# A change to a kernel

A Trainium2 kernel in raw Bass. Each change is traced through the code before it is run; then its result is given, and at the end why.

## The inputs

From the reference program:

~~~python
kernel_name = 'mk_decoder_postln_d1_seqx_r8_68d850'
~~~

The reference program's inputs, by name, type and shape:

~~~text
x: float32 [64, 64, 128]
ctx_768: float32 [64, 64, 96]
L0_attn_g1: float32 [128]
L0_attn_Wq: float32 [1024, 128]
L0_attn_Wkv: float32 [128, 128]
L0_attn_Wout: float32 [128, 1024]
L0_attn_g2: float32 [128]
L0_xattn_Wq: float32 [128, 1024]
L0_xattn_Wk: float32 [96, 1024]
L0_xattn_Wv: float32 [96, 1024]
L0_xattn_Wo: float32 [1024, 128]
L0_xattn_bo: float32 [128]
L0_ffn_Wr: float32 [8, 128]
L0_ffn_br: float32 [8]
L0_ffn_Wl1: float32 [8, 128, 512]
L0_ffn_bl1: float32 [8, 512]
L0_ffn_Wl2: float32 [8, 256, 128]
L0_ffn_bl2: float32 [8, 128]
L0_ffn_biases_N: float32 [8]
~~~

## The kernel

This version passes the check below. Parts that the changes do not touch are left out, as marked.

~~~python
from contextlib import ExitStack
import concourse.bass as bass
from concourse import mybir
F32 = mybir.dt.float32
F32R = mybir.dt.float32r
BF16 = mybir.dt.bfloat16
U32 = mybir.dt.uint32
ALU = mybir.AluOpType
ACT = mybir.ActivationFunctionType
AX = mybir.AxisListType
P = 128
D = 128
SEQ = 64
PB = P // SEQ
HEADS = 16
DH = 64
NBLK = HEADS * DH // P
# ... lines 18 to 20 left out
def later(t, n):
    return t >= n if isinstance(t, int) else True
def decoder(nc, x, ctxT, g1, wqT, wkvT, woutT, g2, xwq, xwk, xwv, xwo, bo, wrT, br, wl1, bl1, wl2, bl2, bN, out, xbuf, zbuf):
    TOK = x.shape[0]
    T = TOK // P
# ... lines 26 to 30 left out
    G = T // GT
    GN = GT * P
    W = NBLK * P
# ... lines 34 to 41 left out
    ROW = D + 2
    XB = 12
# ... lines 44 to 46 left out
    with ctx:
        def sb(name, shape, dt=F32):
            return ctx.enter_context(nc.sbuf_tensor(name, shape, dt))
        def sem(name):
            return ctx.enter_context(nc.semaphore(name))
        bank = [ctx.enter_context(nc.psum_tensor(f"bank{i}", [P, 512], F32)) for i in range(8)]
        ident = sb("ident", [P, P])
        ident_b = sb("ident_b", [P, P], BF16)
        causal = sb("causal", [P, HEADS // 2, SEQ], BF16)
# ... lines 56 to 60 left out
        g2_sb = sb("g2_sb", [P, D])
        bo_sb = sb("bo_sb", [P, D])
# ... lines 63 to 70 left out
        OT = arena[:, 2 * W:3 * W].rearrange("p (a q) -> p a q", a=NBLK)
# ... lines 72 to 75 left out
        xwo_sb = sb("xwo_sb", [P, NBLK, D])
        xwo_swap = sb("xwo_swap", [P, NBLK, D])
# ... lines 78 to 82 left out
        wl2_sb = sb("wl2_sb", [P, NE, NH, D])
        b2_all = sb("b2_all", [P, NE, D])
        y_sum = sb("y_sum", [P, 2, D])
        X = sb("X", [P, T, D])
# ... lines 87 to 90 left out
        xn = sb("xn", [P, 2, D])
        xs = sb("xs", [P, 2, D])
        yS = sb("yS", [P, D])
        yg = sb("yg", [P, D])
# ... lines 95 to 97 left out
        ssq = sb("ssq", [P, HEADS + 1])
        rq = sb("rq", [P, HEADS + 1])
        rinv = sb("rinv", [P, HEADS + 1])
        kn = sb("kn", [P, PB, DH])
        QT = sb("QT", [P, 2, NBLK, P])
        kT = sb("kT", [P, 2, P])
        KT = sb("KT", [P, 2, NBLK, P])
        VBD = sb("VBD", [P, 2, PB, NBLK, P])
        PR = sb("PR", [P, 2, W])
        PT = sb("PT", [P, W])
        L = sb("L", [P, HEADS])
        rL = sb("rL", [P, 2, HEADS])
        mx = sb("mx", [P, HEADS])
        st2 = sb("st2", [P, 6])
        mv2 = sb("mv2", [P, 2])
# ... lines 113 to 119 stand in the diff
        rs3 = sb("rs3", [P, 1])
        cT = sb("cT", [CD, 2, P])
        cT_hi, cT_lo = sb("cT_hi", [CD, 2, P], F32R), sb("cT_lo", [CD, 2, P], F32R)
        xg = sb("xg", [P, K2, GT, ROW])
        blank = sb("blank", [P, ROW], U32)
        fT = sb("fT", [P, GT, P])
        iota8 = sb("iota8", [P, NE])
        tri_b, ones_b = sb("tri_b", [P, P], BF16), sb("ones_b", [P, P], BF16)
        topi = sb("topi", [P, GT, 8], U32)
        topf = sb("topf", [P, GT, 8])
        sc = sb("sc", [P, GT, NE])
        scb = sb("scb", [P, GT, NE])
        top = sb("top", [P, GT, 8])
        smax = sb("smax", [P, GT])
        sh = sb("sh", [P, GT, NE])
# ... lines 135 to 138 left out
        before = sb("before", [P, G + 1, NE], BF16)
# ... lines 140 to 189 left out
        for src, rows, hi, lo in ((xwq, P, xwq_hi, xwq_lo), (xwk, CD, xwk_hi, xwk_lo), (xwv, CD, xwv_hi, xwv_lo)):
            for c in range(2):
                cs = slice(c * HW, (c + 1) * HW)
                slices.append((src[:, cs], rows, hi[:, cs], lo[:, cs]))
# ... lines 194 to 196 left out
        a = {n: sem("a_" + n) for n in (
            "stats", "rstd", "xn", "xT_ps", "xT", "xhi", "xlo", "kv", "q", "sq", "vS", "v0", "v1", "ssq", "pow",
            "cap", "qn", "kn", "knT", "kT", "qT_ps", "qT", "s", "exp", "sum", "norm", "pT_ps", "pT",
            "o", "oT", "y", "yS", "y1", "yrstd", "yn", "yr", "z1", "zrstd", "x1")}
        b = {n: sem("b_" + n) for n in (
            "ctx", "chi", "clo", "xs", "xb", "xT_ps", "xhi", "xlo", "q", "qT",
            "k", "kT0", "kT1", "kT2", "kT3", "v", "v0", "v1", "v2", "v3", "s", "max", "sub", "exp", "norm", "sum",
            "pT_ps", "pT", "o", "oT0", "oT1", "y", "r", "rb", "z1", "zrstd", "x2")}
# ... lines 205 to 207 left out
        hs = {n: sem("h_" + n) for n in (
            "x0", "x1", "x2", "x3", "w0", "w1", "w2", "w3", "T1", "xT", "L1", "b1_now", "silu", "gT",
            "L2", "y_sum", "yb", "put0", "put1", "put2", "put3", "put4", "put5", "put6", "put7", "b1")}
        o = {n: sem("o_" + n) for n in (
            "z0", "z1", "z2", "z3", "z4", "z5", "z6", "z7", "sum", "stats", "mean", "var", "rstd", "nb", "yo", "out")}
        SUM_BANK = (1, 4, 5, 0, 2, 3, 6, 7)
        def pipeline(eng, body, first, last):
            for i in range(first):
                body(i, i % 2)
            with eng.Fori(first // 2, T // 2 - 1) as j:
                body(2 * j, 0)
                body(2 * j + 1, 1)
            for i in range(T - 2, last + 1):
                body(i, i % 2)
        A_FIRST = 8
        CROSS_END = T + 3
# ... lines 224 to 234 stand in the diff
            return GT * g + 6
        def scores_at(g):
            return GT * g + 7
        def places_at(g):
            return GT * g + 8
        def due(i, at):
            return next((g for g in range(G - 1) if at(g) == i), None)
        def tiles_in_turn(cross, slot_tile, meanwhile):
            for i in range(T):
                cross(i, i % 2)
            if not meanwhile:
                slot_tile(-2, -2 % JB)
                slot_tile(-1, -1 % JB)
            cross(T, T % 2)
            slot_tile(0, 0)
# ... lines 250 to 260 left out
        def numbers(eng_type, table, most, t, known):
            n = min(EB, J - t)
            _, values = nc.values_load_multi_w_load_instructions(
                table[0:1, t:t + n], engines=[eng_type], min_val=0, max_val=most,
                skip_runtime_bounds_check_because="an expert is a count of NE - 1 bounds, a row a block within the buckets")
# ... lines 266 to 285 left out
        def b_k(copy, eng, t, c):
            eng.wait_ge(b["k"], 2 * t + c + 1)
            if later(t, 1):
                eng.wait_ge(b["s"], 2 * t)
            copy(KT[:, :, 2 * c:2 * c + 2, :], bank[CHUNK_BANK[c]][:, :].rearrange("d (a p q) -> d p a q", a=2, p=2))\
                .then_inc(b[f"kT{c}"], 1)
        def b_v(copy, eng, t, c):
            p, h = c // 2, c % 2
            eng.wait_ge(b["v"], 2 * t + c + 1)
            if later(t + p, 2):
                eng.wait_ge(b["o"], 2 * (t + p - 1))
            for n in range(PB):
                v = copy(VBD[h * SEQ:(h + 1) * SEQ, p, n, :, 0:DH],
                         bank[CHUNK_BANK[c]][n * SEQ:(n + 1) * SEQ, :].rearrange("k (a d) -> k a d", a=NBLK))
            v.then_inc(b[f"v{c}"], 1)
        def b_oT(copy, eng, t, h):
            eng.wait_ge(b["o"], 2 * t + h + 1)
            if later(t, 1):
                eng.wait_ge(b["y"], 2 * t)
            copy(OT[:, :, h * SEQ:(h + 1) * SEQ], bank[4 + h][:, :].rearrange("d (a q) -> d a q", a=NBLK))\
                .then_inc(b[f"oT{h}"], 1)
        def has(t):
            return 0 <= t < T if isinstance(t, int) else True
        def stage_of(fn, i, p, back):
            t = i - back
            if isinstance(t, int) and not 0 <= t < T:
                return
            fn(t, (p - back) % 2)
        @block.sync
        def _(sp):
            x_v = x.rearrange("(t p) d -> p t d", p=P)
            sp.dma_start(X[:, 0:4, :], x_v[:, 0:4, :]).then_inc(x_first, 16)
# ... lines 318 to 320 left out
            for n, (src, rows, _, _) in enumerate(slices):
# ... lines 322 to 324 left out
                if n == 1:
                    sp.dma_start(wout_sb[:, :, :], woutT).then_inc(w_out, 16)
                    sp.dma_start(g2_sb[:, :], g2.partition_broadcast(P)).then_inc(w_out, 16)
                    sp.dma_start(X[:, 4:T, :], x_v[:, 4:T, :]).then_inc(x_rest, 16)
# ... lines 329 to 333 left out
            def load_rows(t, q):
# ... lines 335 to 344 left out
                sp.dma_start(xin[:, t % XB, :], xbuf[bass.ds(first_row[t], P), :]).then_inc(hs[f"x{q}"], 16)
            def load_weights(t, q):
                if later(t, JB):
                    sp.wait_ge(hs["L1"], t - JB + 1)
                sp.dma_start(w_now[:, q, :], wl1[:, bass.ds(expert[t], 1), :].rearrange("d n h -> d (n h)"))\
# ... lines 350 to 364 left out
            for g in range(G):
                sp.wait_ge(o["yo"], g + 1)
                sp.dma_start(out_v[:, g * GT:(g + 1) * GT, :], X[:, g * GT:(g + 1) * GT, :]).then_inc(o["out"], 16)
            sp.wait_ge(o["out"], 16 * G)
        @block.gpsimd
        def _(pool):
# ... lines 371 to 387 left out
            for h in range(PB):
                pool.wait_ge(consts, 8 + h)
                c = causal[h * SEQ:(h + 1) * SEQ, :, :]
                nc.gpsimd.affine_select(out=c, in_=c, compare_op=ALU.is_ge, fill=FUTURE, base=0,
                                        pattern=[[0, HEADS // 2], [-1, SEQ]], channel_multiplier=1)\
# ... lines 393 to 401 left out
            nc.gpsimd.memset(blank[:, 0:D], 0)
            nc.gpsimd.memset(blank[:, D + 1:ROW], 0)
            nc.gpsimd.memset(blank[:, D:D + 1], NOWHERE).then_inc(consts, 1)
# ... lines 405 to 426 left out
            def weights(t, p):
                pool.wait_ge(a["sum"], 2 * t + 2)
                v = PR[:, p, :].rearrange("q (h k) -> q h k", k=SEQ)
                nc.gpsimd.tensor_tensor(v, v, rL[:, p, :].unsqueeze(2).broadcast_to([P, HEADS, SEQ]), ALU.mult)\
# ... lines 431 to 434 left out
            def z_rstd(t, p):
                pool.wait_ge(a["z1"], 3 * t + 3)
                nc.gpsimd.tensor_tensor(rs3[:, :], ve3[:, :], mhalf[:, 0:1], ALU.pow).then_inc(a["zrstd"], 1)
            def fetch(t, p):
# ... lines 439 to 441 left out
                pool_copy(xs[:, p, :], X[:, bass.ds(t, 1), :].rearrange("q a d -> q (a d)"))\
                  .then_inc(b["xs"], 1)
            def add_bo(t):
# ... lines 445 to 447 left out
                nc.gpsimd.tensor_tensor(X[:, t, :], X[:, t, :], bo_sb[:, :], ALU.add).then_inc(b["xb"], 1)
# ... lines 449 to 460 left out
            def b_weights(t, p):
                pool.wait_ge(b["sum"], 2 * t + 2)
                v = PR[:, p, :].rearrange("q (h k) -> q h k", k=SEQ)
                nc.gpsimd.tensor_tensor(v, v, rL[:, p, :].unsqueeze(2).broadcast_to([P, HEADS, SEQ]), ALU.mult)\
                  .then_inc(b["norm"], 1)
            def cross_tail(t, p):
                pool.wait_ge(b["z1"], 3 * t + 3)
                nc.gpsimd.tensor_tensor(rs3[:, :], ve3[:, :], mhalf[:, 0:1], ALU.pow).then_inc(b["zrstd"], 1)
            def cross(i, p):
                if p == 0 and has(i + 2):
                    fetch(i + 2, 0)
                    fetch(i + 3, 1)
                    add_bo(i + 2)
                    add_bo(i + 3)
                g = (i - GT * 2 - 1) // GT
                sends = {1: (0, 1, 2), 2: (3, 4, 5), 3: (6, 7)}.get(i - GT * 2 - GT * g, ())
                if not 0 <= g < G_A:
# ... lines 478 to 489 stand in the diff
                    send(G - 2, 3)
                if i == 0:
                    body(T + 1, 1)
                    body(T + 2, 0)
                if i == 1:
                    body(T + 3, 1)
                if (g := due(i, places_at)) is not None:
                    route_ids(g)
            def route_ids(g):
                if g >= 1:
                    pool.wait_ge(f[f"sent{(g - 1) % 2}"], 16 * GT * K2 * ((g + 1) // 2))
                if g == 0:
                    pool.wait_ge(w_ids, 16)
                nc.gpsimd.iota(xg[:, :, :, D:D + 1].bitcast(U32), pattern=[[1, K2], [K2, GT], [0, 1]],
                               base=K2 * GT * g, channel_multiplier=K2 * T).then_inc(f["ids"], 1)
            def send(g, n):
# ... lines 506 to 511 left out
                at = bass.IndirectOffsetOnAxis(ap=slot[:, g % 2, k, tt:tt + 1], axis=0)
                nc.gpsimd.indirect_dma_start(out=xbuf, out_offset=at, in_=xg[:, k, tt, :], in_offset=None)\
                  .then_inc(f[f"sent{g % 2}"], 16)
            body(T, 0)
            def put(t, q):
                pool.wait_ge(hs["yb"], t + 1)
                at = bass.IndirectOffsetOnAxis(ap=xin[:, t % XB, D:D + 1].bitcast(U32), axis=0)
                nc.gpsimd.indirect_dma_start(out=zbuf, out_offset=at, in_=yb[:, t % YB, :], in_offset=None,
# ... lines 520 to 533 left out
        def _(act):
# ... lines 535 to 543 left out
            def squares(t, p):
# ... lines 545 to 552 left out
                if later(t, 2):
                    act.wait_ge(a["v0"], t - 1)
# ... lines 555 to 571 left out
            def v_bd(t, p):
# ... lines 573 to 575 left out
                for h in range(2):
                    v = nc.scalar.copy(VBD[h * DH:(h + 1) * DH, p, 1, 0, h * DH:(h + 1) * DH], vS[SEQ:2 * SEQ, p, :])
# ... lines 578 to 592 left out
            def o_T(t, p, s):
# ... lines 594 to 596 left out
                nc.scalar.activation(OT[:, :, s * SEQ:(s + 1) * SEQ],
                                     bank[4 + s][:, :].rearrange("d (a q) -> d a q", a=NBLK), ACT.Copy)\
                  .then_inc(a["oT"], 1)
            def y_evac(t, p):
# ... lines 601 to 603 left out
                nc.scalar.activation(yS[:, :], bank[0][:, 0:D], ACT.Copy).then_inc(a["yS"], 1)
# ... lines 605 to 607 left out
            def body(i, p):
# ... lines 609 to 622 left out
                if isinstance(i, int) and i == 1:
                    act.dma_start(xwo_sb[:, :, :], xwo).then_inc(w_xo, 16)
                    act.dma_start(xwo_swap[0:DH, :, :], xwo[DH:P, :, :]).then_inc(w_xo, 16)
                    act.dma_start(xwo_swap[DH:P, :, :], xwo[0:DH, :, :]).then_inc(w_xo, 16)
# ... lines 627 to 638 left out
            def load_ctx(t):
                act.wait_ge(b["ctx"], 8 * t)
                act.wait_ge(b["clo"], t)
                act.dma_start(cT[:, :, :], ctxT[:, bass.ds(t * P, 2 * P)].rearrange("c (a t) -> c a t", a=2))\
                   .then_inc(b["ctx"], 16)
            def b_q(t, c):
                if later(t, 1):
                    act.wait_ge(b["s"], 2 * t)
                act.wait_ge(b["q"], 2 * t + c + 1)
                nc.scalar.activation(QT[:, :, 2 * c:2 * c + 2, :],
                                     bank[CHUNK_BANK[c]][:, :].rearrange("d (a p q) -> d p a q", a=2, p=2),
                                     ACT.Copy).then_inc(b["qT"], 1)
# ... lines 651 to 656 left out
                    act.wait_ge(b["o"], 2 * t)
                act.wait_ge(b["pT_ps"], 2 * t + c + 1)
                nc.scalar.activation(PT[:, c * HW:(c + 1) * HW], bank[4 + c][:, :], ACT.Copy).then_inc(b["pT"], 1)
            def cross(i, p):
                pair = p == 0 and has(i)
                fresh = p == 1 and has(i)
                if pair:
                    c_hi(i, 0)
                    c_hi(i + 1, 1)
                stage_of(lambda t, q: b_pT(t, q, 0), i, p, 2)
                if pair:
                    b_q(i, 0)
                if p == 1 and has(i + 1):
                    x_hi(i + 1, 0)
                    x_hi(i + 2, 1)
# ... lines 672 to 697 stand in the diff
                    y_evac(T - 2, 0)
                    for c in range(2):
                        o_T(T - 1, 1, c)
                    y_evac(T - 1, 1)
                if (g := due(i, scores_at)) is not None:
                    route_exp(g)
                if (g := due(i, places_at)) is not None:
                    route_rows(g)
            def route_rows(g):
                act.wait_ge(b["x2"], GT * (g + 1))
                if g >= 1:
                    act.wait_ge(f[f"sent{(g - 1) % 2}"], 16 * GT * K2 * ((g + 1) // 2))
                for k in range(K2):
                    nc.scalar.activation(xg[:, k, :, 0:D], X[:, g * GT:(g + 1) * GT, :], ACT.Copy).then_inc(f["xg"], 1)
            def route_T(g):
                act.wait_ge(f["T_ps"], g + 1)
                if g >= 1:
                    act.wait_ge(f["sc_ps"], g)
                nc.scalar.activation(fT[:, :, :].rearrange("d a t -> d (a t)"), bank[T_bank(g)][:, :], ACT.Copy)\
                  .then_inc(f["T"], 1)
# ... lines 718 to 739 left out
            def y_out(t, q):
# ... lines 741 to 743 left out
                nc.scalar.activation(yb[:, t % YB, :], y_sum[:, q % 2, :], ACT.Copy, scale=xin[:, t % XB, D + 1:ROW])\
                  .then_inc(hs["yb"], 1)
            def slot_tile(i, q):
# ... lines 747 to 749 left out
                if i == 4:
                    route_T(G - 1)
# ... lines 752 to 756 left out
            for g in range(G):
                act.wait_ge(o["nb"], g + 1)
                for tt in range(GT):
                    m = nc.scalar.activation(X[:, g * GT + tt, :], bank[SUM_BANK[g]][:, tt * D:(tt + 1) * D], ACT.Identity,
# ... lines 761 to 763 left out
        def _(dve):
            V = nc.vector
            V.memset(VBD[:, :, :, 0, :], 0.0).then_inc(zeroed, 1)
            def split_slice(n):
                _, rows, hi, lo = slices[n]
                dve.wait_ge(staged, 16 * max(n + 1, SELF_SPLITS))
                V.tensor_copy(hi, staging(n)).then_inc(split, 1)
                dve.wait_ge(split, 2 * n + 1)
                V.tensor_tensor(lo, staging(n), hi.bitcast(F32), ALU.subtract).then_inc(split, 1)
            def ln_stats(t, p):
                V.bn_stats(st[:, :], X[:, bass.ds(t, 1), :].rearrange("q a d -> q (a d)")).then_inc(a["stats"], 1)
            def ln_wait(t, p):
                dve.wait_ge(a["stats"], 3 * t + 1)
            def ln_var(t, p):
                V.bn_aggr(mv[:, p, :], st[:, :]).then_inc(a["stats"], 1)
                dve.wait_ge(a["stats"], 3 * t + 2)
                V.tensor_scalar(ve[:, p, :], mv[:, p, 1:2], EPS, None, ALU.add).then_inc(a["stats"], 1)
# ... lines 781 to 784 left out
            def ln_b(t, p):
# ... lines 786 to 788 left out
                V.tensor_scalar(xn[:, p, :], X[:, bass.ds(t, 1), :].rearrange("q a d -> q (a d)"), mv[:, p, 0:1],
# ... lines 790 to 794 left out
            def sums(t, p):
# ... lines 796 to 798 left out
                V.tensor_reduce(ssq[:, :], wide[:, :].rearrange("q (h d) -> q h d", d=DH), AX.X, ALU.add)\
# ... lines 800 to 814 left out
            def v_bd(t, p):
# ... lines 816 to 818 left out
                for h in range(2):
                    v = V.tensor_copy(VBD[h * DH:(h + 1) * DH, p, 0, 0, h * DH:(h + 1) * DH], vS[0:SEQ, p, :])
                v.then_inc(a["v0"], 1)
            def softmax(t, p):
                dve.wait_ge(a["exp"], 2 * (t + 1))
                v = PR[:, p, :].rearrange("q (h k) -> q h k", k=SEQ)
                V.tensor_reduce(L[:, :], v, AX.X, ALU.add).then_inc(a["sum"], 1)
                dve.wait_ge(a["sum"], 2 * t + 1)
                V.reciprocal(rL[:, p, :], L[:, :]).then_inc(a["sum"], 1)
            def y_stats(t, p):
                dve.wait_ge(a["yS"], t + 1)
                V.bn_stats(st2[:, :], yS[:, :]).then_inc(a["y1"], 1)
# ... lines 831 to 834 left out
            def y_scale(t, p):
                dve.wait_ge(a["y1"], 3 * t + 2)
                V.tensor_scalar(ve2[:, :], mv2[:, 1:2], EPS, None, ALU.add).then_inc(a["y1"], 1)
                V.scalar_tensor_tensor(out=yg[:, :], in0=yS[:, :], scalar=mv2[:, 0:1], in1=g2_sb[:, :],
                                       op0=ALU.subtract, op1=ALU.mult).then_inc(a["yn"], 1)
            def z_stats(t, p):
# ... lines 841 to 844 left out
                V.scalar_tensor_tensor(out=r1[:, :], in0=yg[:, :], scalar=rs2[:, :],
                                       in1=X[:, bass.ds(t, 1), :].rearrange("q a d -> q (a d)"),
                                       op0=ALU.mult, op1=ALU.add).then_inc(a["yr"], 1)
                dve.wait_ge(a["yr"], t + 1)
                V.bn_stats(st3[:, :], r1[:, :]).then_inc(a["z1"], 1)
            def z_wait(t, p):
                dve.wait_ge(a["z1"], 3 * t + 1)
            def z_mean(t, p):
                V.bn_aggr(mv3[:, :], st3[:, :]).then_inc(a["z1"], 1)
            def z_var(t, p):
                dve.wait_ge(a["z1"], 3 * t + 2)
                V.tensor_scalar(ve3[:, :], mv3[:, 1:2], EPS, None, ALU.add).then_inc(a["z1"], 1)
            def tail_c(t, p):
                dve.wait_ge(a["zrstd"], t + 1)
                V.tensor_scalar(X[:, bass.ds(t, 1), :].rearrange("q a d -> q (a d)"), r1[:, :], mv3[:, 0:1],
# ... lines 860 to 910 left out
            def b_max(t, p, c):
                dve.wait_ge(b["s"], 2 * t + c + 1)
                v = bank[S_BANK[c]][:, :].rearrange("q (h k) -> q h k", k=SEQ)
                m = mx[:, c * HEADS // 2:(c + 1) * HEADS // 2]
                V.tensor_reduce(m, v, AX.X, ALU.max).then_inc(b["max"], 1)
                dve.wait_ge(b["max"], 2 * t + c + 1)
                if later(t, 2):
                    dve.wait_ge(b["pT_ps"], 2 * (t - 1))
                V.tensor_tensor(PR[:, p, c * HW:(c + 1) * HW].rearrange("q (h k) -> q h k", k=SEQ), v,
                                m.unsqueeze(2).broadcast_to([P, HEADS // 2, SEQ]), ALU.subtract)\
                 .then_inc(b["sub"], 1)
            def b_sum(t, p):
                dve.wait_ge(b["exp"], 2 * (t + 1))
                V.tensor_reduce(L[:, :], PR[:, p, :].rearrange("q (h k) -> q h k", k=SEQ), AX.X, ALU.add)\
                 .then_inc(b["sum"], 1)
                dve.wait_ge(b["sum"], 2 * t + 1)
                V.reciprocal(rL[:, p, :], L[:, :]).then_inc(b["sum"], 1)
# ... lines 928 to 946 stand in the diff
                if i == 1:
                    dve.wait_ge(a["pT_ps"], 2 * T)
# ... lines 949 to 956 stand in the diff
                if p == 1 and has(i + 1):
# ... lines 958 to 972 stand in the diff
                    body(T + 2, 0)
                if i == 1:
                    body(T + 3, 1)
                if (g := due(i, scores_at)) is not None:
                    score_add(g)
                    score_shift(g)
                    score_top(g)
                    pick_which(g)
                    pick_mask(g)
                    pick_count(g)
                if (g := due(i, places_at)) is not None:
                    where_sum(g)
                    where_slot(g)
                    gate_pair(g)
                    gate_row(g)
                if i == places_at(G_A - 1) + 1:
                    table_a_tiles()
                if i == places_at(G_A - 1) + 2:
# ... lines 991 to 993 left out
            V.tensor_scalar(before[:, 0, :], eoff[:, :], 1.0 / P, None, ALU.mult).then_inc(f["before"], 1)
            V.tensor_tensor(upto[:, :, :], iota8[:, :].unsqueeze(2).broadcast_to([P, NE, NE]),
                            iota8[:, :].unsqueeze(1).broadcast_to([P, NE, NE]), ALU.is_ge)
            def score_add(g):
# ... lines 998 to 1001 left out
                V.tensor_tensor(sc[:, :, :], bank[score_bank(g)][:, 0:GT * NE].rearrange("p (a b) -> p a b", a=GT),
                                br_sb[:, :].unsqueeze(1).broadcast_to(shape), ALU.add).then_inc(f["sc"], 1)
                dve.wait_ge(f["sc"], g + 1)
                V.tensor_tensor(scb[:, :, :], sc[:, :, :], bN_sb[:, :].unsqueeze(1).broadcast_to(shape), ALU.add)\
                 .then_inc(f["scored"], 1)
                V.tensor_reduce(smax[:, :], sc[:, :, :], AX.X, ALU.max).then_inc(f["scored"], 1)
# ... lines 1008 to 1025 left out
            def pick_mask(g):
# ... lines 1027 to 1034 left out
                V.tensor_tensor(picked[:, :, :], pick[:, 0, :, :], pick[:, 1, :, :], ALU.add).then_inc(f["picked"], 1)
            def pick_count(g):
                dve.wait_ge(f["picked"], g + 1)
                V.tensor_reduce(here[:, :], picked[:, :, :].rearrange("p a e -> p e a"), AX.X, ALU.add)\
                 .then_inc(f["picks"], 1)
                dve.wait_ge(f["picks"], 4 * g + 4)
                V.tensor_tensor(before[:, g + 1, :], before[:, g, :], here[:, :], ALU.add).then_inc(f["before"], 1)
# ... lines 1042 to 1053 left out
            def where_slot(g):
# ... lines 1055 to 1057 left out
                V.tensor_reduce(slot_f[:, :, :], where[:, :, :, :], AX.X, ALU.add).then_inc(f["slot_f"], 1)
                dve.wait_ge(f["slot_f"], g + 1)
                V.tensor_copy(slot[:, g % 2, :, :], slot_f[:, :, :]).then_inc(f["slot"], 1)
            def gate_pair(g):
# ... lines 1062 to 1066 left out
                V.tensor_reduce(exk[:, :, :], pex[:, :, :, :], AX.X, ALU.add).then_inc(f["gates"], 1)
                dve.wait_ge(f["gates"], 3 * g + 1)
                V.tensor_tensor(es[:, :], exk[:, 0, :], exk[:, 1, :], ALU.add).then_inc(f["gates"], 1)
            def gate_row(g):
# ... lines 1071 to 1075 left out
                V.tensor_tensor(xg[:, :, :, D + 1:ROW], exk[:, :, :].unsqueeze(3),
                                er[:, :].unsqueeze(1).unsqueeze(3).broadcast_to([P, K2, GT, 1]), ALU.mult)\
                 .then_inc(f["gate"], 1)
            def table_a_tiles():
# ... lines 1080 to 1083 left out
                V.tensor_reduce(n_til[:, :], over[:, :, :], AX.X, ALU.add).then_inc(f["tableA"], 1)
# ... lines 1085 to 1090 left out
                V.tensor_reduce(til_end[:, :], til_to[:, :, :], AX.X, ALU.add).then_inc(f["tableA"], 1)
            def table_a_done():
# ... lines 1093 to 1099 left out
                V.tensor_scalar(jump[:, :], n_rem[:, :], -float(P), float(CAP), ALU.mult, ALU.add).then_inc(f["tableA"], 1)
            def table_a_rows():
# ... lines 1102 to 1108 left out
                V.tensor_reduce(e_f[:, tiles], pastA[:, :, :], AX.X, ALU.add).then_inc(f["tableA"], 1)
# ... lines 1110 to 1114 left out
                V.tensor_reduce(row_f[:, tiles], pastA[:, :, :], AX.X, ALU.add).then_inc(f["tableA"], 1)
                dve.wait_ge(f["tableA"], 13)
                V.scalar_tensor_tensor(out=row_f[:, tiles], in0=tile_no[:, 0:n], scalar=float(P), in1=row_f[:, tiles],
                                       op0=ALU.mult, op1=ALU.add).then_inc(f["tableA"], 1)
# ... lines 1119 to 1124 left out
            def table_b_left():
                dve.wait_ge(f["tableB"], 2)
                V.tensor_reduce(n_til[:, :], over[:, :, :], AX.X, ALU.add).then_inc(f["tableB"], 1)
                dve.wait_ge(f["tableB"], 3)
                V.tensor_tensor(n_rem[:, :], n_til[:, :], n_done[:, :], ALU.subtract).then_inc(f["tableB"], 1)
            def table_b_ends():
# ... lines 1131 to 1134 left out
                V.tensor_reduce(til_end[:, :], til_to[:, :, :], AX.X, ALU.add).then_inc(f["tableB"], 1)
            def table_b_jumps():
# ... lines 1137 to 1141 left out
                V.tensor_scalar(jump[:, :], jump[:, :], float(P), float(CAP), ALU.mult, ALU.add).then_inc(f["tableB"], 1)
# ... lines 1143 to 1149 left out
            def table_b_sums():
# ... lines 1151 to 1154 left out
                V.tensor_reduce(e_f[:, tiles], pastB[:, :, :], AX.X, ALU.add).then_inc(f["tableB"], 1)
# ... lines 1156 to 1158 left out
            def table_b_out():
# ... lines 1160 to 1163 left out
                V.tensor_reduce(row_f[:, tiles], pastB[:, :, :], AX.X, ALU.add).then_inc(f["tableB"], 1)
                dve.wait_ge(f["tableB"], 13)
                V.tensor_scalar(til_end[:, 0:1], n_done[:, 0:1], float(P), None, ALU.mult)
                V.scalar_tensor_tensor(out=row_f[:, tiles], in0=tile_no[:, 0:n], scalar=float(P), in1=row_f[:, tiles],
                                       op0=ALU.mult, op1=ALU.add).then_inc(f["tableB"], 1)
                dve.wait_ge(f["tableB"], 14)
                V.tensor_scalar(row_tab[:, tiles], row_f[:, tiles], til_end[:, 0:1], None, ALU.add).then_inc(f["tableB"], 1)
# ... lines 1171 to 1173 left out
            def b1_column(t, q):
# ... lines 1175 to 1178 left out
                V.tensor_copy(b1_now[:, q % 2, :], b1_sb[:, bass.ds(e, 1), :].rearrange("p n h -> p (n h)"))\
                 .then_inc(hs["b1_now"], 1)
            def y_add(t, q):
# ... lines 1182 to 1184 left out
                V.tensor_tensor(y_sum[:, q % 2, :], bank[6 + q % 2][:, 0:D],
                                b2_all[:, bass.ds(known[t], 1), :].rearrange("p n d -> p (n d)"), ALU.add)\
                 .then_inc(hs["y_sum"], 1)
            def gates(t, q):
# ... lines 1189 to 1192 left out
                for c in range(NH):
                    m = V.scalar_tensor_tensor(out=gT[:, q % 2, c * P:(c + 1) * P],
                                               in0=bank[2 + q % 2][:, (NH + c) * P:(NH + c + 1) * P],
                                               scalar=b1_now[:, q % 2, NH + c:NH + c + 1],
                                               in1=sg[:, q % 2, c * P:(c + 1) * P], op0=ALU.add, op1=ALU.mult)
# ... lines 1198 to 1230 left out
            def out_stats(g):
                dve.wait_ge(o["sum"], g + 1)
                for tt in range(GT):
                    m = V.bn_stats(fst[:, g, tt, :], bank[SUM_BANK[g]][:, tt * D:(tt + 1) * D])
# ... lines 1235 to 1240 left out
                V.tensor_scalar(fve[:, g, :], fmv[:, g, :, 1], EPS, None, ALU.add).then_inc(o["var"], 1)
# ... lines 1242 to 1251 left out
        def _(pe):
            M = nc.tensor.matmul
            def three(out_, l_hi, l_lo, r_hi, r_lo):
                M(out_, l_hi, r_lo, start=True, stop=False)
                M(out_, l_lo, r_hi, start=False, stop=False)
                return M(out_, l_hi, r_hi, start=False, stop=True)
# ... lines 1258 to 1264 left out
            def qkv(t, p):
# ... lines 1266 to 1275 left out
                M(bank[1][:, 0:2 * DH], xT[:, p, :], wkv_sb[:, :], start=True, stop=True).then_inc(a["kv"], 1)
# ... lines 1277 to 1291 left out
            def scores(t, p):
# ... lines 1293 to 1297 left out
                for h in range(2):
                    M(bank[6 + h][:, :], ident_b[:, :], causal[:, :, :].rearrange("q h k -> q (h k)"), start=True, stop=False)
                for k in range(NBLK):
                    for h in range(2):
                        r = slice(h * DH, (h + 1) * DH)
                        for s in range(PB):
                            m = M(bank[6 + h][s * SEQ:(s + 1) * SEQ, k * SEQ:(k + 1) * SEQ],
                                  QT[r, p, k, s * SEQ:(s + 1) * SEQ], kT[r, p, s * SEQ:(s + 1) * SEQ],
# ... lines 1306 to 1319 left out
            def values(t, p, s):
                pe.wait_ge(a["pT"], 2 * (t + 1))
                pe.wait_ge(a["v0"], t + 1)
                pe.wait_ge(a["v1"], t + 1)
                M(bank[4 + s][:, :], VBD[:, p, s, 0, :], PT[:, s * HW:(s + 1) * HW], start=True, stop=True)\
                    .then_inc(a["o"], 1)
            def project(t, p):
# ... lines 1327 to 1329 left out
                for k in range(NBLK):
                    m = M(bank[0][:, 0:D], OT[:, k, :], wout_sb[:, k, :], start=(k == 0), stop=(k == NBLK - 1))
# ... lines 1332 to 1359 left out
            def pair_product(t, c, hi, lo, r_hi, r_lo):
                for k in range(2):
                    s = slice((2 * c + k) * P, (2 * c + k + 1) * P)
                    m = three(bank[CHUNK_BANK[c]][:, 2 * k * P:2 * (k + 1) * P], hi[:, s], lo[:, s],
                              r_hi[:, :, :].rearrange("d a t -> d (a t)"), r_lo[:, :, :].rearrange("d a t -> d (a t)"))
                return m
            def b_q(t, c):
                pe.wait_ge(b["xlo"], t + 2)
                if later(t, 1):
                    pe.wait_ge(b[f"v{c}"], t // 2)
                pair_product(t, c, xwq_hi, xwq_lo, xT_hi, xT_lo).then_inc(b["q"], 1)
            def b_k(t, c):
                pe.wait_ge(b["clo"], t + 2)
                pe.wait_ge(b["qT"], 2 * t + c + 1)
                pair_product(t, c, xwk_hi, xwk_lo, cT_hi, cT_lo).then_inc(b["k"], 1)
            def b_v(t, c):
                p, h = c // 2, c % 2
                pe.wait_ge(b[f"kT{c}"], t // 2 + 1)
                if c == 3:
                    pe.wait_ge(b["xlo"], min(t + 4, T))
                cols = slice(h * HW, (h + 1) * HW)
                three(bank[CHUNK_BANK[c]][:, :], cT_hi[:, p, :], cT_lo[:, p, :], xwv_hi[:, cols], xwv_lo[:, cols])\
                    .then_inc(b["v"], 1)
            def b_s(t, p):
                pe.wait_ge(b["qT"], 2 * (t - p) + 4)
                for n in range(4):
                    pe.wait_ge(b[f"kT{n}"], (t - p) // 2 + 1)
# ... lines 1387 to 1393 stand in the diff
                        for s in range(PB):
                            q = slice(s * SEQ, (s + 1) * SEQ)
                            m = M(bank[S_BANK[h]][q, k * SEQ:(k + 1) * SEQ], QT[r, p, k, q], KT[r, p, k, q],
                                  start=True, stop=True)
                        if k == NBLK - 1:
# ... lines 1399 to 1406 stand in the diff
                    blk = c * HBLK + k
                    m = nc.tensor.transpose(bank[4 + c][:, k * P:(k + 1) * P], PR[:, p, blk * P:(blk + 1) * P],
                                            ident[:, :])
                m.then_inc(b["pT_ps"], 1)
            def b_o(t, p):
                pe.wait_ge(b["pT"], 2 * (t + 1))
                for h in range(2):
                    pe.wait_ge(b[f"v{2 * p + h}"], t // 2 + 1)
                for k in range(NBLK):
                    for h in range(2):
                        r = slice(h * DH, (h + 1) * DH)
                        for s in range(PB):
                            half = s if h == 0 else 1 - s
                            m = M(bank[4 + h][half * DH:(half + 1) * DH, k * SEQ:(k + 1) * SEQ], VBD[r, p, s, k, 0:DH],
                                  PT[r, k * P + s * SEQ:k * P + (s + 1) * SEQ], start=True, stop=True)
                        if k == NBLK - 1:
                            m.then_inc(b["o"], 1)
            def b_y(t, p):
                for h in range(2):
                    pe.wait_ge(b[f"oT{h}"], t + 1)
                if t == 0:
                    pe.wait_ge(w_xo, 48)
                if later(t, 1):
                    pe.wait_ge(b["rb"], t)
                lo, hi = slice(0, DH), slice(DH, P)
                even, odd = slice(0, SEQ), slice(SEQ, 2 * SEQ)
                for k in range(NBLK):
# ... lines 1434 to 1441 stand in the diff
                pe.wait_ge(b["x2"], GT * (g + 1))
                if g == G - 1:
                    pe.wait_ge(f["where"], g)
                for tt in range(GT):
                    m = nc.tensor.transpose(bank[T_bank(g)][:, tt * P:(tt + 1) * P], X[:, GT * g + tt, :], ident[:, :])
                m.then_inc(f["T_ps"], 1)
            def route_scores(g):
                pe.wait_ge(f["T"], g + 1)
                if g == 0:
                    pe.wait_ge(w_ffn, 80)
                for tt in range(GT):
                    m = M(bank[score_bank(g)][:, tt * NE:(tt + 1) * NE], fT[:, tt, :], wr_sb[:, :], start=True, stop=True)
                m.then_inc(f["sc_ps"], 1)
            def route_places(g):
                pe.wait_ge(f["picked"], g + 1)
                pe.wait_ge(f["before"], g + 1)
                at = bank[place_bank(g)][:, GT * NE:2 * GT * NE].rearrange("p (a e) -> p a e", a=GT)
                if g in (G_A - 1, G - 1):
                    pe.wait_ge(f["before"], g + 2)
                    M(bank[place_bank(g)][:, 2 * GT * NE:2 * GT * NE + NE], ones_b[:, :], before[:, g + 1, :],
                      start=True, stop=True)
                M(at, tri_b[:, :], picked[:, :, :], start=True, stop=False)
                for tt in range(GT - 1):
                    M(at[:, tt + 1:GT, :], ones_b[:, :], picked[:, tt:tt + 1, :].broadcast_to([P, GT - 1 - tt, NE]),
                      start=False, stop=False)
                M(at, ones_b[:, :], before[:, g, :].unsqueeze(1).broadcast_to([P, GT, NE]), start=False, stop=True)\
                    .then_inc(f["pos"], 1)
            def cross(i, p):
                stage_of(b_s, i, p, 1)
                for at, read in ((T_at, "T"), (scores_at, "sc"), (places_at, "where")):
                    if (g := due(i - 1, at)) is not None:
# ... lines 1473 to 1475 left out
                    slot_tile(-2, -2 % JB)
                    slot_tile(-1, -1 % JB)
                pair = p == 0 and has(i)
                fresh = p == 1 and has(i)
                if pair:
                    b_q(i, 0)
                    b_q(i, 1)
                if p == 1 and has(i + 1):
                    bx_T(i + 1, 0)
                    bx_T(i + 2, 1)
                if fresh:
                    b_v(i - 1, 0)
                stage_of(lambda t, q: b_pT(t, q, 1), i, p, 2)
                if pair:
                    b_q(i, 2)
# ... lines 1491 to 1514 stand in the diff
                        p_T(T - 1, 1, c)
                    project(T - 2, 0)
                    for c in range(2):
                        values(T - 1, 1, c)
                    project(T - 1, 1)
            pe.wait_ge(a["kn"], T)
            bx_T(0, 0)
            bx_T(1, 1)
            body(T, 0)
            pe.wait_ge(a["oT"], 2 * (T - 1))
            pe.wait_ge(a["exp"], 2 * T)
            pe.wait_ge(split, 2 * CROSS_SPLITS)
            def x_T_slot(t, q):
                if t == 0:
# ... lines 1529 to 1532 left out
                nc.tensor.transpose(bank[0][:, 0:P], xin[:, t % XB, 0:D], ident[:, :]).then_inc(hs["T1"], 1)
            def layer1(t, q):
# ... lines 1535 to 1540 left out
                for c in range(2 * NH):
                    m = M(bank[2 + q % 2][:, c * P:(c + 1) * P], w_now[:, q, c * P:(c + 1) * P], xT[:, q % 2, :],
                          start=True, stop=True)
                m.then_inc(hs["L1"], 1)
            def layer2(t, q):
# ... lines 1546 to 1549 left out
                for c in range(NH):
                    m = M(bank[6 + q % 2][:, 0:D], gT[:, q % 2, c * P:(c + 1) * P],
                          wl2_sb[:, bass.ds(e, 1), c, :].rearrange("h n d -> h (n d)"), start=(c == 0), stop=(c == NH - 1))
                m.then_inc(hs["L2"], 1)
            known = {}
            def slot_tile(i, q):
# ... lines 1556 to 1562 left out
                if i == 4:
                    route_T(G - 1)
                if i == 6:
                    route_scores(G - 1)
                if i == 12:
                    route_places(G - 1)
# ... lines 1569 to 1579 left out
            for g in range(G):
                sum_free(g)
                M(bank[SUM_BANK[g]][:, :], ident[:, :], X[:, g * GT:(g + 1) * GT, :].rearrange("q a d -> q (a d)"),
                  start=True, stop=False)
            for g in range(G):
                pe.wait_ge(o[f"z{g}"], 16)
                M(bank[SUM_BANK[g]][:, :], ident[:, :], z_group[g][:, :, 0, :], start=False, stop=False)
                M(bank[SUM_BANK[g]][:, :], ident[:, :], z_group[g][:, :, 1, :], start=False, stop=True).then_inc(o["sum"], 1)
def kernel(x, ctx_768, L0_attn_g1, L0_attn_Wq, L0_attn_Wkv, L0_attn_Wout, L0_attn_g2, L0_xattn_Wq, L0_xattn_Wk,
# ... lines 1589 to 1593 left out
    def lay(v, shape=None, order=None):
        v = np.asarray(v)
        if shape is not None:
            v = v.reshape(shape)
        if order is not None:
# ... lines 1599 to 1632 left out
~~~

## The check

Each version is built for the chip and then run in the instruction-level simulator with its race detector on. The run must end, and the outputs must be finite and agree with the reference within bounds. A version can fail by a data race, a semaphore race, a deadlock, NaN or inf, wrong values, a read of memory that it has not written, or a refusal by the build. The simulator fills memory that was never written with NaN and refuses most reads of bytes that still belong to an earlier tile.

## Change 1, to the kernel above

~~~diff
--- before.py
+++ after.py
@@ -113,7 +113,7 @@
         ve2 = sb("ve2", [P, 1])
         rs2 = sb("rs2", [P, 1])
         r1 = sb("r1", [P, D])
-        r2 = sb("r2", [P, D])
+        r2 = sb("r2", [P, 2, D])
         st3 = sb("st3", [P, 6])
         mv3 = sb("mv3", [P, 2])
         ve3 = sb("ve3", [P, 1])
@@ -224,11 +224,11 @@
         CONSTS = 18
         TABLE_A, TABLE_B = 15, 15
         def T_bank(g):
-            return 1 if g == G - 1 else 4
+            return 1 if g == G - 1 else 7
         def score_bank(g):
-            return 1 if g == G - 1 else 4
+            return 1 if g == G - 1 else 7
         def place_bank(g):
-            return 1 if g == G - 1 else 4
+            return 1 if g == G - 1 else 7
         LATE_SENDS = {2: 2, 4: 4, 6: 5, 8: 6, 10: 7}
         LAST_SENDS = {16: 0, 19: 1, 22: 2, 24: 3, 27: 4, 30: 5, 32: 6, 34: 7}
         def T_at(g):
@@ -478,12 +478,13 @@
                     sends = ()
                 if i == T + 1:
                     sends = (0, 1)
+                late = p == 1 and has(i)
                 if sends:
                     send(g, sends[0])
-                stage_of(b_weights, i, p, 1)
+                stage_of(b_weights if late else cross_tail, i, p, 1 if late else 3)
                 if sends:
                     send(g, sends[1])
-                stage_of(cross_tail, i, p, 2)
+                stage_of(cross_tail if late else b_weights, i, p, 3 if late else 1)
                 if len(sends) > 2:
                     send(g, sends[2])
                 if i == T + 2:
@@ -672,26 +673,23 @@
                 stage_of(lambda t, q: b_exp(t, q, 0), i, p, 1)
                 if pair:
                     b_q(i, 1)
-                if fresh:
-                    b_v(nc.scalar.copy, act, i - 1, 0)
                 stage_of(lambda t, q: b_pT(t, q, 1), i, p, 2)
                 stage_of(lambda t, q: b_exp(t, q, 1), i, p, 1)
+                if pair:
+                    b_q(i, 2)
+                    b_q(i, 3)
+                for h in range(2):
+                    stage_of(lambda t, q: b_oT(nc.scalar.copy, act, t, h), i, p, 2)
                 if p == 1 and has(i + 1):
                     load_ctx(i + 1)
                 if pair:
-                    b_q(i, 2)
-                    b_q(i, 3)
-                stage_of(lambda t, q: b_oT(nc.scalar.copy, act, t, 0), i, p, 2)
-                if pair:
                     b_k(nc.scalar.copy, act, i, 0)
+                    b_k(nc.scalar.copy, act, i, 2)
                 if fresh:
-                    b_v(nc.scalar.copy, act, i - 1, 2)
+                    for c in (0, 2, 3):
+                        b_v(nc.scalar.copy, act, i - 1, c)
                 if (g := due(i, T_at)) is not None:
                     route_T(g)
-                if pair:
-                    b_k(nc.scalar.copy, act, i, 2)
-                if fresh:
-                    b_v(nc.scalar.copy, act, i - 1, 3)
                 if isinstance(i, int) and i == 0:
                     for c in range(2):
                         p_T(T - 1, 1, c)
@@ -928,19 +926,23 @@
             def b_add_y(t, p):
                 dve.wait_ge(b["y"], 2 * (t + 1))
                 dve.wait_ge(b["xb"], t + 1)
-                V.tensor_tensor(r1[:, :], bank[5][:, 0:D], X[:, t, :], ALU.add).then_inc(b["r"], 1)
+                if later(t, 1):
+                    dve.wait_ge(b["rb"], t)
+                V.tensor_tensor(r1[:, :], bank[4][:, 0:D], X[:, t, :], ALU.add).then_inc(b["r"], 1)
                 dve.wait_ge(b["r"], t + 1)
-                V.tensor_tensor(r2[:, :], bank[1][:, 0:D], r1[:, :], ALU.add).then_inc(b["rb"], 1)
+                if later(t, 2):
+                    dve.wait_ge(b["x2"], t - 1)
+                V.tensor_tensor(r2[:, p, :], bank[1][:, 0:D], r1[:, :], ALU.add).then_inc(b["rb"], 1)
             def b_stats(t, p):
                 dve.wait_ge(b["rb"], t + 1)
-                V.bn_stats(st3[:, :], r2[:, :]).then_inc(b["z1"], 1)
+                V.bn_stats(st3[:, :], r2[:, p, :]).then_inc(b["z1"], 1)
                 dve.wait_ge(b["z1"], 3 * t + 1)
                 V.bn_aggr(mv3[:, :], st3[:, :]).then_inc(b["z1"], 1)
                 dve.wait_ge(b["z1"], 3 * t + 2)
                 V.tensor_scalar(ve3[:, :], mv3[:, 1:2], EPS, None, ALU.add).then_inc(b["z1"], 1)
             def b_tail_b(t, p):
                 dve.wait_ge(b["zrstd"], t + 1)
-                V.tensor_scalar(X[:, bass.ds(t, 1), :].rearrange("q a d -> q (a d)"), r2[:, :], mv3[:, 0:1],
+                V.tensor_scalar(X[:, bass.ds(t, 1), :].rearrange("q a d -> q (a d)"), r2[:, p, :], mv3[:, 0:1],
                                 rs3[:, :], ALU.subtract, ALU.mult).then_inc(b["x2"], 1)
             dve.wait_ge(w_cross, 16)
             def cross(i, p):
@@ -949,8 +951,10 @@
                     dve.wait_ge(a["norm"], T)
                 pair = p == 0 and has(i)
                 fresh = p == 1 and has(i)
+                stage_of(b_add_y, i, p, 3)
                 stage_of(lambda t, q: b_max(t, q, 0), i, p, 1)
-                stage_of(b_tail_b, i, p, 3)
+                if p == 0 and i <= T:
+                    stage_of(b_tail_b, i, p, 4)
                 if pair:
                     c_lo(i, 0)
                     c_lo(i + 1, 1)
@@ -958,15 +962,14 @@
                     x_lo2(i + 1, 0)
                     x_lo2(i + 2, 1)
                 stage_of(lambda t, q: b_max(t, q, 1), i, p, 1)
+                stage_of(b_stats, i, p, 3)
+                stage_of(b_sum, i, p, 1)
                 if fresh:
                     b_v(V.tensor_copy, dve, i - 1, 1)
-                stage_of(b_sum, i, p, 1)
-                stage_of(lambda t, q: b_oT(V.tensor_copy, dve, t, 1), i, p, 2)
+                else:
+                    stage_of(b_tail_b, i, p, 3)
                 if pair:
                     b_k(V.tensor_copy, dve, i, 1)
-                stage_of(b_add_y, i, p, 2)
-                stage_of(b_stats, i, p, 2)
-                if pair:
                     b_k(V.tensor_copy, dve, i, 3)
                 if i == 0:
                     body(T + 1, 1)
@@ -1387,7 +1390,7 @@
                 if later(t, 1):
                     pe.wait_ge(b["sub"], 2 * t)
                 if later(t, 2):
-                    pe.wait_ge(b["r"], t - 1)
+                    pe.wait_ge(b["oT1"], t - 1)
                 for k in range(NBLK):
                     for h in range(2):
                         r = slice(h * DH, (h + 1) * DH)
@@ -1399,8 +1402,8 @@
                             m.then_inc(b["s"], 1)
             def b_pT(t, p, c):
                 pe.wait_ge(b["norm"], t + 1)
-                if later(t, 1):
-                    pe.wait_ge(b["oT0"], t)
+                if c == 0 and later(t, 1):
+                    pe.wait_ge(b["r"], t)
                 if c == 1 and has(t + 1):
                     pe.wait_ge(b["sub"], 2 * (t + 1) + 1)
                 for k in range(HBLK):
@@ -1434,8 +1437,8 @@
                     g = dict(start=(k == 0), stop=(k == NBLK - 1))
                     M(bank[1][0:SEQ, 0:D], OT[lo, k, even], xwo_sb[lo, k, :], **g)
                     m0 = M(bank[1][SEQ:P, 0:D], OT[lo, k, odd], xwo_swap[lo, k, :], **g)
-                    M(bank[5][0:SEQ, 0:D], OT[hi, k, odd], xwo_sb[hi, k, :], **g)
-                    m1 = M(bank[5][SEQ:P, 0:D], OT[hi, k, even], xwo_swap[hi, k, :], **g)
+                    M(bank[4][0:SEQ, 0:D], OT[hi, k, odd], xwo_sb[hi, k, :], **g)
+                    m1 = M(bank[4][SEQ:P, 0:D], OT[hi, k, even], xwo_swap[hi, k, :], **g)
                 m0.then_inc(b["y"], 1)
                 m1.then_inc(b["y"], 1)
             def route_T(g):
@@ -1491,24 +1494,21 @@
                     b_q(i, 3)
                 if fresh:
                     b_v(i - 1, 1)
+                    b_v(i - 1, 2)
                 stage_of(b_o, i, p, 2)
                 if pair:
-                    b_k(i, 0)
-                    b_k(i, 1)
-                if fresh:
-                    b_v(i - 1, 2)
-                stage_of(b_y, i, p, 2)
-                if (g := due(i, T_at)) is not None:
-                    route_T(g)
-                if (g := due(i, scores_at)) is not None:
-                    route_scores(g)
-                if (g := due(i, places_at)) is not None:
-                    route_places(g)
-                if pair:
-                    b_k(i, 2)
-                    b_k(i, 3)
+                    for c in range(4):
+                        b_k(i, c)
                 if fresh:
                     b_v(i - 1, 3)
+                stage_of(b_y, i, p, 2)
+                for at, route in ((T_at, route_T), (scores_at, route_scores), (places_at, route_places)):
+                    if (g := due(i, at)) is not None:
+                        if p == 0 and has(i):
+                            pe.wait_ge(b["kT0"], i // 2 + 1)
+                        else:
+                            pe.wait_ge(b["v0"], (min(i, T) - 1) // 2 + 1)
+                        route(g)
                 if isinstance(i, int) and i == 0:
                     pe.wait_ge(b["kT3"], 1)
                     for c in range(2):
~~~

### Trace

1. Hunks in order.
 - `r2` becomes `[P, 2, D]`, +512 bytes per partition.
 - `T_bank`, `score_bank`, `place_bank` go from 4 to 7 for g < G-1.
 - Pool: `cross_tail` moves from back 2 to 3; `late` picks its order against `b_weights`.
 - Scalar: both `b_oT` halves; new order of `b_q`, `load_ctx`, `b_k`, `b_v`.
 - Vector: `b_add_y` reads bank 4 at back 3 with new `rb` and `x2` waits; tails at back 3 or 4.
 - Tensor: `b_s` waits `oT1`, `b_pT` waits `r` for c=0 only, `b_y` writes bank 4, b_k/b_v/b_y are reordered, and routes wait on `kT0` or `v0`.

2. `r2` indexing. `stage_of` passes `(p - back) % 2`. For t=5: `b_add_y` and `b_stats` at i=8, p=0 get slot 1, and the tail at back 3 gets 1. For t=4: add at i=7 gets slot 0, and the tail at i=8, back 4, gets 0. The slots agree. Every printed use of `r2` carries the new index.

3. Is every tail run exactly once? Back 4 runs at even i ≤ T, so even t up to T-4. Back 3 runs when not fresh: even i gives odd t up to T-1 (i=T+2), and i=T+1 gives t=T-2. With T=32: 0..28 even, 30, and all the odd tiles. None is doubled or missed.

4. Do `mv3`, `ve3`, `rs3` survive until the late tail? t=4: stats at i=7, then the tail at the head of i=8 before `b_stats(5)`, then tail 5 in i=8. Pool writes `rs3` for 5 only after `b["z1"]` reaches 18, whose increments follow tail 4 on Vector. Pool reads `ve3` for t before `zrstd`, and the tail waits `zrstd` ahead of the next stats. Closed.

5. `r1` and `r2` reuse. `dve.wait_ge(b["rb"], t)` closes the old read of `r1`. `dve.wait_ge(b["x2"], t - 1)` covers tile t-2, the last user of the slot. For t=5 at i=8, x2 ≥ 4 needs tail 3, run at i=6; for t=6 at i=9, x2 ≥ 5 needs tail 4, run at i=8. Both lie earlier on Vector, so there is no self-wait.

6. Pool against Vector. Even i=8: Vector runs stats 5, sum 7, then tail 5; Pool runs `cross_tail(5)` first, then weights 7. Odd i=7: Pool runs weights 6, then `cross_tail(4)`, and tail 4 waits until i=8. At i=T+1, `late` is False, so `cross_tail(30)` leads and Vector's tail 30 follows stats 30. No cycle.

7. Bank 4. Its sequence for tile t is pT c=0, `b_o` h=0, `b_y`, and the read in `b_add_y`. `b_pT(t,0)` waits `r` ≥ t, so y of t-1 has been read. The removed `oT0` wait: `b_y(t-1)` already waited `oT0` ≥ t and `oT1` ≥ t on the in-order tensor queue. `b_o` waits `pT`. `b_y` waits `oT0` ≥ t+1, so `b_o`'s writes are finished and evacuated before the `hi`-row matmuls reach bank 4. In `b_y` the `lo` rows write bank 1 and the `hi` rows bank 4, so two row tiles do not share a bank at once. The first k starts each half on its own quadrants, which matches the Trainium skill's PSUM page on the zero region. Ordered.

8. Bank 5. `S_BANK` is not printed, but the `sub` wait of 2(t+1)+1 in c=1 points to `S_BANK[0]` = 5. `b_s(t)` waits `oT1` ≥ t-1: at i=8, t=7, that is oT1 of tiles 0..5, made by Scalar at i=7. y no longer sits in bank 5, so `r` is not needed there. `b_pT(6,1)` waits sub ≥ 15, tile 7's first half, after which bank 5 is free; oT1(5) is behind `b_y(5)`. At t=T-1 there is no next score, so that wait is not required.

9. Cycle test, i=8. Tensor: s(7), pT(6), q(8), o(6), k(8), y(6), route. The place of `b_pT(6,0)` is unprinted; it needs r ≥ 6, Vector's first act at i=8, which needs y(5) from i=7. `b_k` needs qT 2 and 3, which Scalar now makes before `b_oT`; its exp(7,1) needs Vector's max(7,1), which waits on no later matmul. `b_oT(6)` needs o(6), issued before `b_k`. `b_y(6)` needs rb ≥ 6, again from add 5. Progress holds.

10. i=9, odd. Tensor issues v(8,0), v 1 and 2, o(7), v 3, y(7). Scalar's v 2 and 3 wait `o` ≥ 16, the two increments of o(7), issued ahead of anything needing those copies. v 3's xlo ≥ 12 comes from `x_lo2` before Vector's max c=1. `b_o(7)` reads v2 and v3 of the pair (6,7), copied at i=7. `load_ctx(10)` needs `clo` ≥ 10, which c_lo(8) and (9) gave.

11. Routes in bank 7. `T_at` is 4g+6, for GT=4. At i=10, g=1, tensor waits kT0 ≥ 6; i=10 is the sixth pair, and Scalar copies k 0 before its `route_T`. x2 ≥ 8 needs tail 7, run at Vector i=10. Scores at i=11: v0 ≥ 6, copied at i=11. Places at i=12: kT0 ≥ 7. At i=T: v0 ≥ 31//2+1 = 16, reached at i=T-1. Is bank 7 overwritten too soon? The loop on `due(i - 1, at)` waits `f[read]` near the head of the next step, before `b_q(.,0)` or `b_v(.,0)`. `CHUNK_BANK` is unprinted; the waits fit bank 7 as chunk 0.

12. Bank 7 also serves `layer2` for odd q. The last route there is at cross(T); only `slot_tile(0, 0)` and `slot_tile(1, 1)` follow before cross(T+1) waits on `where`. The first odd second layer has to follow a first layer of tile 1. The exact slot stages are unprinted, but nothing printed reaches bank 7 earlier.

13. Start. At i=0 tensor runs k 0..3, then waits kT3; Vector copies 1 and 3 together. `OT`'s first cross write waits `o` ≥ 1, which follows project(T-1) on tensor. `r1` and `st3` of the self phase end at i=1; add 0 is at i=3. Operands stay on engines that can reach PSUM.

14. The riskiest new access is the route into bank 7 beside the chunk traffic, closed by the `kT0`/`v0` waits and the next step's `f[read]` wait, subject to the unprinted bank map. Next is y in bank 4, closed by the `r` wait. No fault follows from the printed lines; the forecast is a pass.

Verdict before the run: it passes the check (chance of passing: 83 in 100).

### Result

The version passed the check. It also gave the right result on a Trainium2 chip.

## Why change 1 passed

A near version deadlocked:

~~~text
DeadlockException: Deadlock detected!
simulate(): machine quiescent with 20 timeline(s) still parked — deadlock:
  core 0 I-11155: parked on SemWait { wait: SyncWait { sync_type: semaphore, id: 173, ant_name: Some("b_sub"), wait_mode: sem_ge_imm, wait_value: Some(7), wait_reg: None }, receive_overhead_ns: 29 }
  core 0 I-1592: parked on SemWait { wait: SyncWait { sync_type: semaphore, id: 185, ant_name: Some("b_z1"), wait_mode: sem_ge_imm, wait_value: Some(6), wait_reg: None }, receive_overhead_ns: 35 }
[cut]
~~~

From that version to this one:

~~~diff
--- before.py
+++ after.py
@@ -114,5 +114,5 @@
         rs2 = sb("rs2", [P, 1])
         r1 = sb("r1", [P, D])
-        r2 = sb("r2", [P, D])
+        r2 = sb("r2", [P, 2, D])
         st3 = sb("st3", [P, 6])
         mv3 = sb("mv3", [P, 2])
@@ -931,10 +931,10 @@
                 V.tensor_tensor(r1[:, :], bank[4][:, 0:D], X[:, t, :], ALU.add).then_inc(b["r"], 1)
                 dve.wait_ge(b["r"], t + 1)
-                if later(t, 1):
-                    dve.wait_ge(b["x2"], t)
-                V.tensor_tensor(r2[:, :], bank[1][:, 0:D], r1[:, :], ALU.add).then_inc(b["rb"], 1)
+                if later(t, 2):
+                    dve.wait_ge(b["x2"], t - 1)
+                V.tensor_tensor(r2[:, p, :], bank[1][:, 0:D], r1[:, :], ALU.add).then_inc(b["rb"], 1)
             def b_stats(t, p):
                 dve.wait_ge(b["rb"], t + 1)
-                V.bn_stats(st3[:, :], r2[:, :]).then_inc(b["z1"], 1)
+                V.bn_stats(st3[:, :], r2[:, p, :]).then_inc(b["z1"], 1)
                 dve.wait_ge(b["z1"], 3 * t + 1)
                 V.bn_aggr(mv3[:, :], st3[:, :]).then_inc(b["z1"], 1)
@@ -943,5 +943,5 @@
             def b_tail_b(t, p):
                 dve.wait_ge(b["zrstd"], t + 1)
-                V.tensor_scalar(X[:, bass.ds(t, 1), :].rearrange("q a d -> q (a d)"), r2[:, :], mv3[:, 0:1],
+                V.tensor_scalar(X[:, bass.ds(t, 1), :].rearrange("q a d -> q (a d)"), r2[:, p, :], mv3[:, 0:1],
                                 rs3[:, :], ALU.subtract, ALU.mult).then_inc(b["x2"], 1)
             dve.wait_ge(w_cross, 16)
~~~

The riskiest point is the split tail. At `i = t + 3`, `stage_of(b_add_y, i, p, 3)` heads Vector's step. An even tile's `b_tail_b`, up to tile T-4, comes one step later at back 4, behind the next tile's add. Two `r2` halves and `dve.wait_ge(b["x2"], t - 1)` keep this right: add 1 at i=4 has no `x2` wait, and add 2 at i=5 needs `x2` ≥ 1, given by tail 0 at i=4.

The near version kept one `r2` and waited `b["x2"]` ≥ t. At i=4, add 1 waits for `x2` ≥ 1, but tail 0 stands behind it on the same in-order Vector queue, so it cannot run. The message fits. `b_z1` ≥ 6 is 3·1+3, Pool's `cross_tail` for tile 1, whose stats never ran. `b_sub` ≥ 7 is tile 3's first subtraction, which follows add 1 on Vector. `b_pT(2, 1)` has exactly this wait; Scalar's wait in `b_exp` is not printed, so the message does not settle which of the two is the waiter. Vector's own parked wait falls in the cut part.

The rule comes from the code: a wait cannot be met by a later instruction of its own queue. The near version on a chip: not run.

The trace in hindsight. The forecast was right. Step 5 decided it: it placed tails 3 and 4 before adds 5 and 6 and excluded a self-wait, which is exactly the near version's fault. Steps 2, 3 and 4 supply the slot match, the single run of each tail, and the safety of the single `mv3`, `ve3` and `rs3`. Step 8 inferred `S_BANK`, step 9 did not see the place of `b_pT(6,0)`, step 11 inferred `CHUNK_BANK`, and step 12 rested on unprinted slot stages. The simulator pass settles these doubts for the checker's race and deadlock rules; the separate chip run shows a right result there.

To carry over. When a software-pipelined tail moves behind the next tile's producer on the same queue, check that the producer's buffer-reuse wait counts only tails already issued, and that the buffer has enough slots for that looser wait.
